# A change to a kernel

A Trainium2 kernel in Tile for eight cores. Each change is traced through the code before it is run; then its result is given, and at the end why.

## The inputs

From the reference program:

~~~python
kernel_name = 'mk_adaln_ffn_d2_seqx_r4_01d0be'
~~~

The reference program's inputs, by name, type and shape, before any split over the cores:

~~~text
x: bfloat16 [16, 256, 256]
cond_1024: bfloat16 [16, 256]
L0_cond_W: bfloat16 [256, 512]
L0_cond_b: bfloat16 [256]
L0_cond_alpha: bfloat16 [256]
L0_ffn_gate_w: bfloat16 [256, 8]
L0_ffn_gate_b: bfloat16 [8]
L0_ffn_w1: bfloat16 [8, 256, 1024]
L0_ffn_b1: bfloat16 [8, 1024]
L0_ffn_w2: bfloat16 [8, 1024, 256]
L0_ffn_b2: bfloat16 [8, 256]
L1_cond_router_w: bfloat16 [8, 256]
L1_cond_router_t_w: bfloat16 [8, 256]
L1_cond_router_bias: bfloat16 [8]
L1_cond_sw1: bfloat16 [512, 256]
L1_cond_sw3: bfloat16 [512, 256]
L1_cond_sw2: bfloat16 [256, 512]
L1_cond_rw1: bfloat16 [8, 128, 256]
L1_cond_rw2: bfloat16 [8, 256, 128]
L1_ffn_w1: bfloat16 [1024, 256]
L1_ffn_b1: bfloat16 [1024]
L1_ffn_w2: bfloat16 [256, 1024]
L1_ffn_b2: bfloat16 [256]
~~~

## The kernel

This version passes the check below. Parts that the changes do not touch are left out, as marked.

~~~python
import concourse.bass as bass
import concourse.tile as tile
from concourse import mybir
from concourse.masks import make_identity
from concourse.libnrt import PhysicalAddress, get_dma_mask_from_physical, logical_to_physical_core_id
BF = mybir.dt.bfloat16
F16 = mybir.dt.float16
F32 = mybir.dt.float32
U32 = mybir.dt.uint32
A = mybir.AluOpType
AF = mybir.ActivationFunctionType
AX = mybir.AxisListType
ET = mybir.EngineType
GROUP = [list(range(8))]
MAGIC = 12582912.0
D = 256
T = 256
NEWTON = 5
def input_shard_spec():
    s = ("core_a", "core_b", "hbm")
    return {"x": (s, None, None), "cond_1024": (s, None)}
def kernel(tc, ins, outs):
    nc = tc.nc
    with tc.sbuf_pool(name="const", bufs=1) as cp:
        K(tc, ins, outs[0], cp).run()
class K:
    def __init__(self, tc, ins, out, cp):
        self.tc, self.nc, self.ins, self.out = tc, tc.nc, ins, out
        self.cp = cp
        nc = tc.nc
        self.V, self.S, self.G, self.PE = nc.vector, nc.scalar, nc.gpsimd, nc.tensor
    def bank(self, shape, dt=F32, name="pt"):
        return self.ps.tile(shape, dt, name=name, tag="b", bufs=self.nb)
    def c(self, shape, dt, name):
        return self.cp.tile(shape, dt, name=name)
    def t(self, shape, dt, name):
        return self.tp.tile(shape, dt, name=name)
    def tc_tile(self, shape, dt, name):
        return self.tp.tile(shape, dt, name=name, bufs=1)
    def run(self):
        with self.tc.sbuf_pool(name="mw", bufs=1) as self.mw:
            self.load()
            self.nb = 2
            with self.tc.psum_pool(name="psh", bufs=1, reuse_waits="tile") as self.ps:
                self.head()
            with self.tc.psum_pool(name="psr", bufs=1, reuse_waits="tile") as self.prt:
                self.route_tiles()
                with self.tc.psum_pool(name="ps0", bufs=1, reuse_waits="tile") as self.ps, self.tc.sbuf_pool(name="rnnp", bufs=1) as self.tp:
                    self.rnn()
                self.nb = 6
                with self.tc.sbuf_pool(name="fall", bufs=1, reuse_waits="tile") as self.tp, self.tc.psum_pool(name="psf", bufs=1, reuse_waits="tile") as self.ps:
                    self.route0()
            with self.tc.sbuf_pool(name="moep", bufs=2, reuse_waits="tile") as self.tp, self.tc.psum_pool(name="ps1", bufs=1, reuse_waits="tile") as self.ps:
                with self.tc.manual_schedule(engines={ET.PE, ET.Activation, ET.DVE, ET.Pool}):
                    self.moe()
        with self.tc.sbuf_pool(name="late", bufs=1, reuse_waits="tile") as self.cp, self.tc.sbuf_pool(name="latet", bufs=3, reuse_waits="tile") as self.tp:
            self.land = self.c([128, 4, 8, D], BF, "land")
            self.pid = self.nc.partition_id()
            self.nb = 4
            with self.tc.psum_pool(name="ps2", bufs=1, reuse_waits="tile") as self.ps:
                with self.tc.manual_schedule(engines={ET.PE, ET.Activation, ET.DVE}):
                    self.cond1()
                    self.quant_x()
                    self.ffn1()
                self.store()
    def load(self):
# ... lines 67 to 82 stand in the diff
        for nm, n in [("L1_ffn_b1", 8), ("L1_ffn_b2", 2), ("L0_ffn_b1", 64), ("L0_ffn_b2", 16)]:
            nc.gpsimd.dma_start(self.vec[r0:r0 + n, :], flat(nm))
            r0 += n
        self.gw = c([128, 2, 8], BF, "gw")
        sy.dma_start(self.gw[:], ins["L0_ffn_gate_w"][:, :].rearrange("(k p) e -> p k e", p=128))
        self.gb_bc = c([128, 8], BF, "gb_bc")
        sy.dma_start(self.gb_bc[:], ins["L0_ffn_gate_b"][None, :].to_broadcast([128, 8]))
        self.w1s = mw([128, 8, 2, 1024], "w1s")
        self.w2s = mw([128, 8, 8, D], "w2s")
        self.f1 = mw([128, 8, D], "f1")
        self.f2 = mw([128, 2, 1024], "f2")
        for e in range(8):
            if e == 2:
                sy.dma_start(self.f1[:], ins["L1_ffn_w1"][:, :].rearrange("(o p) i -> p o i", p=128))
                sy.dma_start(self.f2[:], ins["L1_ffn_w2"][:, :].rearrange("(o p) i -> p o i", p=128))
            sy.dma_start(self.w1s[:, e], ins["L0_ffn_w1"][e].rearrange("(k p) f -> p k f", p=128))
            sy.dma_start(self.w2s[:, e], ins["L0_ffn_w2"][e].rearrange("(k p) f -> p k f", p=128))
        self.s13T = c([128, 2, 8, 128], BF, "s13T")
        self.s2T = c([128, 4, 2, 128], BF, "s2T")
        self.r1T = c([128, 2, 8, 128], BF, "r1T")
# ... lines 103 to 106 left out
        sy.dma_start(self.rb_bc[:], ins["L1_cond_router_bias"][None, :].to_broadcast([128, 8]))
        self.fb2_bc = c([128, D], BF, "fb2_bc")
        sy.dma_start(self.fb2_bc[:], ins["L1_ffn_b2"][None, :].to_broadcast([128, D]))
        self.rw_tok = c([8, 2, D], BF, "rw_tok")
        sy.dma_start(self.rw_tok[:, 0, :], ins["L1_cond_router_w"][:, :])
        sy.dma_start(self.rw_tok[:, 1, :], ins["L1_cond_router_t_w"][:, :])
        m2 = lambda ap: ap.rearrange("p k a b -> p k (a b)")
        sy.dma_start_transpose(m2(self.s13T[:, :, 0:4]), ins["L1_cond_sw1"][:, :])
        sy.dma_start_transpose(m2(self.s13T[:, :, 4:8]), ins["L1_cond_sw3"][:, :])
        sy.dma_start_transpose(m2(self.r1T[:]), ins["L1_cond_rw1"][:, :, :].flatten_outer_dims())
        sy.dma_start_transpose(m2(self.s2T[:]), ins["L1_cond_sw2"][:, :])
        sy.dma_start_transpose(self.r2T[:].rearrange("p a b c -> p (a b c)").unsqueeze(1), ins["L1_cond_rw2"][:, :, :].flatten_outer_dims())
    def head(self):
        c, V, S, G, PE, ident = self.c, self.V, self.S, self.G, self.PE, self.ident
        self.vecT = c([128, 98], F32, "vecT")
        act0 = c([128, 1], F32, "act0")
        V.memset(act0[:], 0.0)
        self.S.activation(act0[:], act0[:], AF.Sigmoid)
        self.wz = wz = c([128, 512], BF, "wz")
        V.memset(wz[:], 0.0)
# ... lines 127 to 135 stand in the diff
        self.nleak = c([128, 2], F32, "nleak")
        self.kleak = c([128, 4], F32, "kleak")
        self.nalpha = c([128, 2], F32, "nalpha")
        V.tensor_scalar(self.leak[:], vecT[:, 2:4], -1.0, 1.0, op0=A.mult, op1=A.add)
        V.tensor_scalar(self.kleak[:, 0:2], self.leak[:], 0.9, None, op0=A.mult)
        V.tensor_scalar(self.kleak[:, 2:4], self.leak[:], -0.9, None, op0=A.mult)
        V.tensor_scalar(self.nleak[:], vecT[:, 2:4], 1.0, -1.0, op0=A.mult, op1=A.add)
        V.tensor_scalar(self.nalpha[:], vecT[:, 2:4], -1.0, None, op0=A.mult)
        self.condb = c([128, 2, 2], BF, "condb")
        V.tensor_copy(self.condb[:].rearrange("p s c -> p (s c)"), vecT[:, 4:8])
        self.c16 = c([128, 2, 2], F16, "c16")
        V.tensor_scalar(self.c16[:].rearrange("p s c -> p (s c)"), vecT[:, 4:8], 6e4, -6e4, op0=A.min, op1=A.max)
        self.lc = c([128, 2, 2], F16, "lc")
        V.tensor_tensor(self.lc[:], self.c16[:], self.leak[:].unsqueeze(1).to_broadcast([128, 2, 2]), A.mult)
        self.xc = c([128, 2, 512], F16, "xc")
        for s in range(2):
            V.tensor_scalar(self.xc[:, :, s * T:(s + 1) * T], self.xT[:, :, s * T:(s + 1) * T], 6e4, -6e4, op0=A.min, op1=A.max)
        self.ident16 = c([128, 128], F16, "ident16")
        V.tensor_copy(self.ident16[:], ident[:])
        self.nid16 = c([128, 128], F16, "nid16")
        V.tensor_scalar(self.nid16[:], ident[:], -1.0, None, op0=A.mult)
        self.dal = c([128, 2, 128], F16, "dal")
        self.dle = c([128, 2, 128], F16, "dle")
        for k in range(2):
            G.tensor_scalar(self.dle[:, k, :], ident[:], self.leak[:, k:k + 1], 0.0, op0=A.mult, op1=A.add)
        for k in range(2):
            G.tensor_scalar(self.dal[:, k, :], ident[:], self.nalpha[:, k:k + 1], 0.0, op0=A.mult, op1=A.add)
        self.Wh16 = c([128, 2, D], F16, "Wh16")
        G.tensor_copy(self.Wh16[:], self.WT[:, 0:2, :])
    def late_consts(self):
        c, V, G, PE, ident = self.c, self.V, self.G, self.PE, self.ident
# ... lines 167 to 171 left out
        G.tensor_copy(self.sel8[:], ident[:8, :8].unsqueeze(2).to_broadcast([8, 8, 128]))
# ... lines 173 to 179 left out
        G.tensor_copy(self.sel16[:], ident[:8, :8].unsqueeze(2).to_broadcast([8, 8, 128]))
        self.iota512 = c([128, 512], F16, "iota512")
        G.iota(self.iota512[:], pattern=[[1, 512]], base=1, channel_multiplier=0, allow_small_or_imprecise_dtypes=True)
        self.iotap = c([128, 8], F32, "iotap")
        G.iota(self.iotap[:], pattern=[[128, 8]], base=1, channel_multiplier=1, allow_small_or_imprecise_dtypes=True)
        self.ones_r = c([1, 128], F32, "ones_r")
        G.memset(self.ones_r[:], 1.0)
        self.identf = c([128, 128], F32, "identf")
        G.tensor_copy(self.identf[:], ident[:])
    def gates(self, s, pg, P):
        PE = self.PE
# ... lines 191 to 197 left out
    def rnn(self):
        V, S, G, PE, t = self.V, self.S, self.G, self.PE, self.t
# ... lines 200 to 204 left out
        prs = [self.ps.tile([128, T], F32, name=f"pr{k}", tag=f"pr{k}", bufs=1) for k in range(2)]
        for s in range(2):
            z = {n: t([128, 2, T], F16, f"{n}{s}") for n in "gufqdmJ"}
            z["H"] = t([128, 2, 258], F16, f"H{s}")
            z["x"] = self.xc[:, :, s * T:(s + 1) * T]
            z["HT"] = self.HT[:, :, s * T:(s + 1) * T]
            z["pg"] = [self.ps.tile([128, 2, T], F32, name=f"pg{s}{k}", tag=f"pg{s}{k}", bufs=1) for k in range(2)]
            z["pr"] = prs
            V.tensor_copy(z["H"][:, :, 1:2], self.c16[:, s, :].unsqueeze(2))
            un.append(z)
        K2 = range(2)
        def xpart(s, it):
            z = un[s]
            for k in K2:
                for j in K2:
                    PE.matmul(z["pg"][k][:, 0, :], self.WT[:, 2 + j, k * 128:(k + 1) * 128], self.xT[:, j, s * T:(s + 1) * T], start=j == 0, stop=it == 0 and j == 1)
        def hpart(s, it):
            z = un[s]
            if it:
                for k in K2:
                    for j in K2:
                        PE.matmul(z["pg"][k][:, 0, :], self.Wh16[:, j, k * 128:(k + 1) * 128], z["H"][:, j, 1:1 + T], start=False, stop=j == 1)
        def sig(s, it, k):
            z = un[s]
            S.activation(z["g"][:, k, :], z["pg"][k][:, 0, :], AF.Sigmoid, bias=self.b0[:, k:k + 1])
        def mulu(s, it, k):
            z = un[s]
            V.tensor_tensor(z["u"][:, k, :], z["g"][:, k, :], z["x"][:, k, :], A.mult)
            if it == 0 and k == 1:
                V.tensor_tensor(z["u"][:, :, 0:1], z["u"][:, :, 0:1], self.lc[:, s, :].unsqueeze(2), A.add)
        def pre(s, it, k):
            z = un[s]
            if not it:
                return
            P = z["H"][:, k, 1:1 + T]
            if it < 3:
# ... lines 241 to 245 left out
        def tanh(s, it, k):
            z = un[s]
            dst = z["HT"] if it == LAST else z["f"]
            S.activation(dst[:, k, :], z["pg"][k][:, 1, :] if it else z["u"][:, k, :], AF.Tanh)
        def sq(s, it, k):
            z = un[s]
            if it < 3:
                S.activation(z["q"][:, k, :], z["f"][:, k, :], AF.Square)
# ... lines 254 to 260 stand in the diff
                return
            PE.matmul(z["pr"][k][:], nid16[:], z["m"][:, k, :] if it == 3 else z["H"][:, k, 2:2 + T], start=True, stop=False)
            PE.matmul(z["pr"][k][:], id16[:], (z["HT"] if it == LAST else z["f"])[:, k, :], start=False, stop=True)
        def jac(s, it, k):
            z = un[s]
            if it < 3:
                a, b = (self.kleak[:, 2 + k:3 + k], self.kleak[:, k:k + 1]) if it == 0 else (self.nleak[:, k:k + 1], self.leak[:, k:k + 1])
                (G if k else V).tensor_scalar(z["J"][:, k, :], z["q"][:, k, :], a, b, op0=A.mult, op1=A.add)
        def scan(s, it, k):
            z = un[s]
            if it == 0:
                V.tensor_tensor_scan(z["H"][:, k, 2:2 + T], z["J"][:, k, :], z["f"][:, k, :], 0.0, op0=A.mult, op1=A.add)
            elif it < 3:
                V.tensor_tensor_scan(z["d"][:, k, :], z["J"][:, k, :], z["pr"][k][:], 0.0, op0=A.mult, op1=A.add)
            else:
                V.tensor_tensor_scan(z["H"][:, k, 2:2 + T], z["J"][:, k, :], z["pr"][k][:], self.vecT[:, 4 + 2 * s + k:5 + 2 * s + k], op0=A.mult, op1=A.add)
        def add(s, it, k):
# ... lines 278 to 287 stand in the diff
                sig(*f, 0)
                sig(*f, 1)
                mulu(*f, 0)
# ... lines 291 to 322 stand in the diff
                    S.copy(self.vecT[:, 8:98], pv[:])
            f = (1, LAST)
            self.route_logits(0)
            hpart(*f)
            rpart(0, LAST, 1)
# ... lines 328 to 334 stand in the diff
            for k in K2:
# ... lines 336 to 342 stand in the diff
                rpart(*f, k)
                S.activation(un[1]["d"][:, k, :], un[1]["pr"][k][:], AF.Square, accum_out=self.res[:, 2 + k:3 + k])
    def converged(self):
        V, PE, c = self.V, self.PE, self.c
        ok = c([128, 4], F32, "okr")
        V.tensor_scalar(ok[:], self.res[:], 1e-4, None, op0=A.is_le)
        pk = self.psr[:, 448:452]
        PE.matmul(pk, self.ones[:], ok[:], start=True, stop=True)
        nok = c([128, 1], F32, "nok")
        V.tensor_reduce(nok[:], pk, AX.X, A.add)
        oki = c([128, 1], mybir.dt.int32, "oki")
        V.tensor_copy(oki[:], nok[:])
        _, v = self.nc.values_load_multi_w_load_instructions(oki[0:1, 0:1], min_val=0, max_val=512, skip_runtime_bounds_check_because="a count of 512 zeros and ones")
        return v[0]
    def slow_rnn(self):
        V, S, G, PE, t, tc = self.V, self.S, self.G, self.PE, self.tc_tile, self.tc
        H = [t([128, 2, 258], F16, f"sH{s}") for s in range(2)]
        g, u, f, q, d = (t([128, 2, T], F16, f"s{n}") for n in "gufqd")
        J = t([128, 2, T], F16, "sJ")
        for s in range(2):
            V.memset(H[s][:], 0.0)
            V.tensor_copy(H[s][:, :, 1:2], self.c16[:, s, :].unsqueeze(2))
        def sweep(s, out):
            pg = self.bank([128, 2, T], F32, "spg")
            pre = self.bank([128, 2, T], F32, "spre")
            self.gates(s, pg, H[s])
            for k in range(2):
                S.activation(g[:, k, :], pg[:, k, :], AF.Sigmoid, bias=self.b0[:, k:k + 1])
            V.tensor_tensor(u[:], g[:], self.xc[:, :, s * T:(s + 1) * T], A.mult)
            for k in range(2):
                V.scalar_tensor_tensor(pre[:, k, :], H[s][:, k, 1:1 + T], self.leak[:, k:k + 1], u[:, k, :], op0=A.mult, op1=A.add)
            S.activation(out, pre[:], AF.Tanh)
        with tc.For_i(0, T):
            for s in range(2):
                sweep(s, f[:])
                V.tensor_tensor(q[:], f[:], f[:], A.mult)
                V.tensor_tensor(u[:], f[:], H[s][:, :, 2:2 + T], A.subtract)
                for k in range(2):
                    V.tensor_scalar(J[:, k, :], q[:, k, :], self.nleak[:, k:k + 1], self.leak[:, k:k + 1], op0=A.mult, op1=A.add)
                    V.tensor_tensor_scan(d[:, k, :], J[:, k, :], u[:, k, :], 0.0, op0=A.mult, op1=A.add)
                V.tensor_tensor(H[s][:, :, 2:2 + T], H[s][:, :, 2:2 + T], d[:], A.add)
                V.tensor_scalar(H[s][:, :, 2:2 + T], H[s][:, :, 2:2 + T], 1.0, -1.0, op0=A.min, op1=A.max)
        for s in range(2):
            sweep(s, self.HT[:, :, s * T:(s + 1) * T])
    def absmax(self, i):
        V = self.V
        if i == 0:
            c = self.c
            self.sw1 = c([128, 8], F32, "sw1")
            self.sw2 = c([128, 2], F32, "sw2")
            self.am2 = c([128, 2, 4], F32, "am2")
        if i < 4:
            V.tensor_reduce(self.sw1[:, i * 2:i * 2 + 2], self.f1[:, i * 2:i * 2 + 2], AX.X, A.max, apply_absolute_value=True)
        else:
            i -= 4
            V.tensor_reduce(self.am2[:, i // 2, (i % 2) * 2:(i % 2) * 2 + 2], self.f2[:, i // 2, (i % 2) * 512:(i % 2) * 512 + 512].rearrange("p (a b) -> p a b", a=2), AX.X, A.max, apply_absolute_value=True)
    def scales(self, w):
        V, c = self.V, self.c
        if w == 0:
            self.isw = c([128, 10], F32, "isw")
            sw, isw = self.sw1, self.isw[:, 0:8]
        else:
            V.tensor_reduce(self.sw2[:], self.am2[:], AX.X, A.max)
            sw, isw = self.sw2, self.isw[:, 8:10]
        V.tensor_scalar(sw[:], sw[:], 1e-8, 1.0 / 127.0, op0=A.max, op1=A.mult)
        V.reciprocal(isw, sw[:])
    def quantise(self, i):
        G, isw = self.G, self.isw
        if i == 0:
            self.q1 = self.mw.tile([128, 8, D], BF, name="q1")
            self.q2w = self.mw.tile([128, 2, 1024], BF, name="q2w")
        q1, q2w = self.q1, self.q2w
        qt = self.t([128, 512], F32, "qt")
        if i < 4:
            for j in range(2):
                o = i * 2 + j
                G.tensor_scalar(qt[:, j * D:(j + 1) * D], self.f1[:, o, :], isw[:, o:o + 1], MAGIC, op0=A.mult, op1=A.add)
            G.tensor_scalar(q1[:, i * 2:i * 2 + 2, :].rearrange("p a b -> p (a b)"), qt[:], -MAGIC, 1.0, op0=A.add, op1=A.mult)
            if i == 3:
                self.nc.sync.dma_start_transpose(self.f1T[:].rearrange("p a b c -> p (a b) c"), q1[:].rearrange("p a b -> p (a b)"))
        else:
            o = i - 4
            sl = (slice(None), o // 2, slice((o % 2) * 512, (o % 2) * 512 + 512))
            G.tensor_scalar(qt[:], self.f2[sl], isw[:, 8 + o // 2:9 + o // 2], MAGIC, op0=A.mult, op1=A.add)
            G.tensor_scalar(q2w[sl], qt[:], -MAGIC, 1.0, op0=A.add, op1=A.mult)
            if o == 3:
                self.nc.sync.dma_start_transpose(self.f2T[:].rearrange("p a b c -> p (a b) c"), q2w[:].rearrange("p a b -> p (a b)"))
    def prep(self):
        c, S, G, PE, ident = self.c, self.S, self.G, self.PE, self.ident
# ... lines 432 to 439 left out
    def diagonals(self):
        G, c = self.G, self.c
        self.dg = c([128, 2, 2, 128], F32, "dgs")
        for j in range(2):
            for k in range(2):
                src = self.isw[:, 8 + k:9 + k] if j else self.sw2[:, k:k + 1]
# ... lines 446 to 448 left out
    def out_scales(self):
        c, S, G, PE = self.c, self.S, self.G, self.PE
        self.swb = c([128, 2, D], F32, "swb")
        pw = self.bank([128, 2, D])
        for j in range(2):
            for k in range(2):
                PE.matmul(pw[:, j, k * 128:(k + 1) * 128], self.ones[:], self.dg[:, j, k, :], start=True, stop=True)
        S.copy(self.swb[:], pw[:])
        self.b2r = c([128, D], F32, "b2r")
        G.tensor_tensor(self.b2r[:], self.swb[:, 1], self.fb2_bc[:], A.mult)
# ... lines 459 to 461 left out
    def top2(self, scores, tiles):
        V = self.V
        mx, ix, ixf, oh = tiles
# ... lines 465 to 476 left out
        self.mx = c([128, 4, 8], F32, "amx")
# ... lines 478 to 481 left out
        self.cnt = c([128, 8], F32, "cnt")
# ... lines 483 to 493 left out
    def route_half(self, s):
        V, S, PE = self.V, self.S, self.PE
# ... lines 496 to 511 left out
    def route_counts(self):
        V, PE, m = self.V, self.PE, self.m
# ... lines 514 to 518 left out
        V.tensor_copy(self.cnt[:], pc)
        PE.matmul(pr, self.upper[:], m[:], start=True, stop=False, skip_group_check=True)
        for t in range(3):
            PE.matmul(pr[:, t + 1:4, :], self.onesb[:], m[:, t, :].unsqueeze(1).to_broadcast([128, 3 - t, 8]), start=False, stop=t == 2, skip_group_check=True)
        V.scalar_tensor_tensor(self.rk1[:], pr, 1.0, m[:], op0=A.add, op1=A.mult)
    def route0(self):
        V, S, G, PE, c, nc = self.V, self.S, self.G, self.PE, self.c, self.nc
# ... lines 526 to 528 left out
        pw = self.bank([128, 512], F32, "pw")
# ... lines 530 to 538 left out
        _, self.cv = nc.values_load_multi_w_load_instructions(self.ii[0:1, 0:8], engines=[ET.PE, ET.Activation, ET.DVE], min_val=1, max_val=512, skip_runtime_bounds_check_because="clamped to the range when written")
    def slots(self):
        V = self.V
        off, pslot, pj, pos = self.slot_tiles
        V.tensor_tensor_scan(off[:], self.ones[:, 0:8], self.cnt[:], 0.0, op0=A.mult, op1=A.add)
        V.tensor_tensor(off[:], off[:], self.cnt[:], A.subtract)
        V.tensor_scalar(self.ii[:, 8:16], off[:], 0.0, 1024.0, op0=A.max, op1=A.min)
        V.tensor_tensor(pslot[:], self.rk1[:], off[:].unsqueeze(1).to_broadcast([128, 4, 8]), A.add)
        V.tensor_tensor(pj[:], self.oh[:], pslot[:].unsqueeze(1).to_broadcast([128, 2, 4, 8]), A.mult)
        V.tensor_reduce(pos[:], pj[:].rearrange("p j t e -> p (j t) e"), AX.X, A.add)
        V.tensor_copy(self.pos16[:], pos[:])
    def positions(self):
        S, PE, c = self.S, self.PE, self.c
        pp = self.bank([8, 128], F16)
        PE.transpose(pp[:], self.pos16[:], self.ident16[:])
        self.posT = c([8, 128], F16, "posT")
        S.copy(self.posT[:], pp[:])
    def positions2(self):
        S, PE, c, posT = self.S, self.PE, self.c, self.posT
        self.posbc = c([128, 2, 512], F16, "posbc")
        for j in range(2):
            pb = self.bank([128, 512])
            for t in range(4):
                PE.matmul(pb[:, t * 128:(t + 1) * 128], self.sel16[:, j * 4 + t, :], posT[:], start=True, stop=True)
            S.copy(self.posbc[:, j, :], pb[:])
    def moe(self):
        nc, V, S, G, PE, c = self.nc, self.V, self.S, self.G, self.PE, self.c
        self.x1b = c([128, 2, 512], BF, "x1b")
        yT = [self.tc_tile([128, 1536], BF, f"yT{k}") for k in range(2)]
        py = [self.ps.tile([128, 512], F32, name=f"py{k}", tag=f"y{k}", bufs=1) for k in range(2)]
# ... lines 569 to 575 stand in the diff
            eng = {"p": PE, "a": S, "v": V}[nm]
            r = eng.shape_register(e % 4)
            eng.move_shape([r], [[(1, self.cv[e])]])
            E[e][nm] = r
        def dy(e, ap, nm):
            if nm not in E[e]:
                width(e, nm)
            return ap.shape_from_register(E[e][nm])
        def onehot(e, ts):
            if ts[0] == 0:
                E[e]["OH"] = self.t([128, 4, 512], BF, "OH")
            for t in ts:
                V.tensor_scalar(dy(e, E[e]["OH"][:, t, :], "v"), dy(e, self.iota512[:], "v"), self.rk1[:, t, e:e + 1], None, op0=A.is_equal)
        def gather(e):
            xs = E[e]["xs"] = self.t([128, 2, 512], BF, "xs")
            for k in range(2):
                px = self.bank([128, 512])
# ... lines 593 to 598 left out
        def up(e, f):
# ... lines 600 to 602 left out
            ph = self.bank([128, 512])
            for k in range(2):
                PE.matmul(dy(e, ph[:], "p"), self.w1s[:, e, k, f * 128:(f + 1) * 128], dy(e, xs[:, k, :], "p"), start=k == 0, stop=k == 1)
            bcol = self.vecT[:, 18 + e * 8 + f:19 + e * 8 + f]
            if f != 4:
                S.activation(dy(e, h1[:, f, :], "a"), dy(e, ph[:], "a"), AF.Relu, bias=bcol)
            else:
                V.tensor_scalar(dy(e, h1[:, f, :], "v"), dy(e, ph[:], "v"), bcol, 0.0, op0=A.add, op1=A.max)
        def down(e, k):
            for f in range(8):
                PE.matmul(dy(e, py[k][:], "p"), self.w2s[:, e, f, k * 128:(k + 1) * 128], dy(e, E[e]["h1"][:, f, :], "p"), start=f == 0, stop=f == 7)
            bcol, dst = self.vecT[:, 82 + e * 2 + k:83 + e * 2 + k], yT[k][:, bass.ds(self.ov[e], 512)]
            if k:
# ... lines 616 to 670 stand in the diff
                for k in range(2):
                    b = h * 2 + i
                    PE.transpose(pt[:, i, k, :], yT[k][:, b * 128:(b + 1) * 128], self.ident[:])
            (S.copy if h % 2 else V.tensor_copy)(ysl[:, h * 2:h * 2 + 2], pt[:])
# ... lines 675 to 681 stand in the diff
        for t in range(4):
            for k in range(2):
                PE.matmul(pl[:, t, :], self.condbc[:, (t // 2) * 2 + k, :], self.rwT[:, 1, k, :], start=k == 0, stop=False)
            for k in range(2):
                PE.matmul(pl[:, t, :], self.x1b[:, k, t * 128:(t + 1) * 128], self.rwT[:, 0, k, :], start=False, stop=k == 1)
        sg = c([128, 4, 8], F32, "sg")
        S.activation(sg[:], pl[:], AF.Tanh, scale=0.5)
        V.tensor_scalar(sg[:], sg[:], 0.5, 0.5, op0=A.mult, op1=A.add)
        sel = c([128, 4, 8], F32, "sel")
        V.tensor_tensor(sel[:], sg[:], self.rb_bc[:].unsqueeze(1).to_broadcast([128, 4, 8]), A.add)
# ... lines 692 to 697 left out
        V.tensor_reduce(den[:], ss[:], AX.X, A.add)
# ... lines 699 to 704 left out
        V.reciprocal(rec[:], rec[:])
        V.tensor_tensor(rec[:], rec[:], ok[:], A.mult)
        bc = lambda a: a[:].unsqueeze(2).to_broadcast([128, 4, 8])
# ... lines 708 to 711 left out
    def spread(self):
        PE = self.PE
        pm = self.ps.tile([8, 512], BF, name="pm", tag="y0", bufs=1)
        for t in range(4):
            PE.transpose(pm[:, t * 128:(t + 1) * 128], self.cb[:, t, :], self.ident[:])
        cT = self.c([8, 512], BF, "cT")
        self.V.tensor_copy(cT[:], pm[:])
        self.wb = self.c([128, 8, 512], BF, "wb")
        nc = self.nc
        dr = nc.dram_tensor("cTd", [8, 512], BF)
        nc.sync.dma_start(dr[:, :], cT[:])
        for j in range(0, 8, 2):
            nc.sync.dma_start(self.wb[:, j:j + 2, :].rearrange("p a b -> p (a b)"), dr[j:j + 2, :].flatten()[None, :].to_broadcast([128, 1024]))
    def warm(self, n):
# ... lines 726 to 748 stand in the diff
        if act:
            S.activation(h[:], src, AF.Identity, scale=scale, bias=bias)
        else:
            V.tensor_scalar(h[:], src, scale, bias, op0=A.mult, op1=A.add)
        V.tensor_scalar(dst, h[:], 1024.0, 1024.0, op0=A.max, op1=A.subtract)
    def cond1(self):
        V, S, PE, c, t = self.V, self.S, self.PE, self.c, self.t
        x1b = self.x1b
        HS = c([128, 12, 512], BF, "HS")
        gl = c([128, 8, 512], BF, "gl")
        self.k1024 = c([128, 1], F32, "k1024")
# ... lines 760 to 797 stand in the diff
            for i in (10, 11):
                acc(i, k)
            V.tensor_reduce(mx2[:, k:k + 1], pys[k][:], AX.X, A.max)
        mx1 = c([128, 1], F32, "mx1")
        V.tensor_reduce(mx1[:], mx2[:], AX.X, A.max)
        self.mx1, self.pys = mx1, pys
# ... lines 804 to 817 stand in the diff
        for i in range(2):
            tt = slice((2 * h + i) * 128, (2 * h + i + 1) * 128)
            for k in range(2):
                PE.matmul(px[:, i, k * 128:(k + 1) * 128], self.xT[:, k, tt], self.ident[:], start=i == 0 and k == 0, stop=False, skip_group_check=True)
            for b in range(8):
                PE.matmul(px[:, i, :], self.OHT[:, b, tt], self.ysl[:, b].rearrange("p k d -> p (k d)"), start=False, stop=i == 1 and b == 7, skip_group_check=True)
        return lambda: V.tensor_tensor(self.x1s[:, 2 * h:2 * h + 2], px[:], self.swb[:, 1].unsqueeze(1).to_broadcast([128, 2, D]), A.mult)
    def ffn1(self):
        V, S, G, PE, c, t = self.V, self.S, self.G, self.PE, self.c, self.t
        hs = c([128, 8, 512], F32, "hs")
        h16 = c([128, 8, 512], F16, "hh")
        hb = c([128, 8, 512], BF, "hb")
# ... lines 830 to 832 left out
        G.tensor_scalar(c1[:], self.sw1[:], self.c0[:, 0:1], 1.0 / 3.0, op0=A.mult, op1=A.mult)
        G.tensor_scalar(rb1[:], self.b1s[:], self.c0[:, 1:2], 3.0, op0=A.mult, op1=A.mult)
        G.tensor_scalar(rb1[:], rb1[:], MAGIC, MAGIC, op0=A.add, op1=A.subtract)
        G.tensor_tensor(rb1[:], rb1[:], c1[:], A.mult)
        for o in range(8):
            p = self.bank([128, 512]) if o < 4 else self.ps.tile([128, 512], F32, name=f"ph{o}", tag="m", bufs=2) if o < 6 else self.ps.tile([128, 512], F32, name=f"ph{o}", tag=f"y{o - 6}", bufs=1)
            for k in range(2):
                PE.matmul(p[:], self.f1T[:, o, k, :], self.qx[:, k, :], start=k == 0, stop=k == 1)
            V.tensor_reduce(hm[:, o:o + 1], p[:], AX.X, A.max)
            S.activation(hs[:, o, :], p[:], AF.Relu, scale=c1[:, o:o + 1], bias=rb1[:, o:o + 1])
        V.tensor_tensor(hm[:], hm[:], c1[:], A.mult)
# ... lines 844 to 883 stand in the diff
    def store(self):
        nc, tc, land = self.nc, self.tc, self.land
# ... lines 886 to 906 stand in the diff
~~~

## The check

Each version is built for the chip and then run in the instruction-level simulator with its race detector on. The run must end, and the outputs must be finite and agree with the reference within bounds. A version can fail by a data race, a semaphore race, a deadlock, NaN or inf, wrong values, a read of memory that it has not written, or a refusal by the build. The simulator fills memory that was never written with NaN and refuses most reads of bytes that still belong to an earlier tile. Tile gives a tile its slot at its first write; tiles of one tag take their slots in the order in which the code first writes them, while other ready work may be reordered; a deadlock over slots is found when the kernel is built.

## Change 1, to the kernel above

~~~diff
--- before.py
+++ after.py
@@ -67,16 +67,21 @@
         nc, ins, c = self.nc, self.ins, self.c
         sy, ac = nc.sync, nc.scalar
         mw = lambda shape, name: self.mw.tile(shape, BF, name=name)
-        self.vec0 = c([8, 128], BF, "vec0")
+        self.vec0 = c([128, 8], BF, "vec0")
         self.vec = c([90, 128], BF, "vec")
         flat = lambda nm: (ins[nm][:, :].flatten() if len(ins[nm].shape) == 2 else ins[nm][:]).rearrange("(n p) -> n p", p=128)
-        ac.dma_start(self.vec0[0:2, :], flat("L0_cond_b"))
-        ac.dma_start(self.vec0[2:4, :], flat("L0_cond_alpha"))
-        ac.dma_start(self.vec0[4:8, :], flat("cond_1024"))
+        col = lambda nm: (ins[nm][:, :].flatten() if len(ins[nm].shape) == 2 else ins[nm][:]).rearrange("(n p) -> p n", p=128)
+        with nc.allow_non_contiguous_dma("a few hundred elements, one per partition"):
+            sy.dma_start(self.vec0[:, 0:2], col("L0_cond_b"))
+            ac.dma_start(self.vec0[:, 2:4], col("L0_cond_alpha"))
+            ac.dma_start(self.vec0[:, 4:8], col("cond_1024"))
         self.xT = c([128, 2, 512], BF, "xT")
-        sy.dma_start_transpose(self.xT[:], ins["x"][:, :, :].flatten_outer_dims())
         self.WT = c([128, 4, D], BF, "WT")
-        sy.dma_start_transpose(self.WT[:], ins["L0_cond_W"][:, :])
+        xf = ins["x"][:, :, :].flatten_outer_dims()
+        sy.dma_start_transpose(self.WT[:, 2:4], ins["L0_cond_W"][:, D:2 * D])
+        sy.dma_start_transpose(self.xT[:, :, 0:T], xf[0:T, :])
+        sy.dma_start_transpose(self.xT[:, :, T:2 * T], xf[T:2 * T, :])
+        sy.dma_start_transpose(self.WT[:, 0:2], ins["L0_cond_W"][:, 0:D])
         self.ident = c([128, 128], BF, "ident")
         make_identity(nc, self.ident[:])
         r0 = 0
@@ -127,9 +132,7 @@
         pw = self.bank([128, 512], F32, "pw")
         for i in range(7):
             PE.matmul(pw[:], wz[:, 0:128], wz[:], start=True, stop=True)
-        pv = self.bank([128, 8], BF)
-        PE.transpose(pv[:], self.vec0[:], ident[:8, :8])
-        V.tensor_copy(self.vecT[:, 0:8], pv[:])
+        V.tensor_copy(self.vecT[:, 0:8], self.vec0[:])
         vecT = self.vecT
         self.b0 = vecT[:, 0:2]
         self.leak = c([128, 2], F32, "leak")
@@ -254,7 +257,7 @@
         def mm(s, it):
             z = un[s]
             if it == 3:
-                V.tensor_tensor(z["m"][:], z["J"][:], z["H"][:, :, 1:1 + T], A.mult)
+                G.tensor_tensor(z["m"][:], z["J"][:], z["H"][:, :, 1:1 + T], A.mult)
         def rpart(s, it, k):
             z = un[s]
             if not it:
@@ -278,10 +281,13 @@
             z = un[s]
             if it in (1, 2):
                 V.tensor_tensor(z["H"][:, k, 2:2 + T], z["H"][:, k, 2:2 + T], z["d"][:, k, :], A.add)
-        def block(b, f):
+        def block(b, f, spare=()):
             jac(*b, 0)
             jac(*b, 1)
+            mm(*f)
             scan(*b, 0)
+            if spare:
+                self.absmax(spare[0])
             hpart(*f)
             rpart(*b, 1)
             if f[1]:
@@ -291,32 +297,37 @@
                 pre(*f, 0)
                 mulu(*f, 1)
                 pre(*f, 1)
+            else:
+                mulu(*f, 0)
+                mulu(*f, 1)
             tanh(*f, 0)
             sq(*f, 0)
             add(*b, 0)
             scan(*b, 1)
             tanh(*f, 1)
             add(*b, 1)
+            if spare:
+                self.absmax(spare[1])
             sq(*f, 1)
-            mm(*f)
             rpart(*f, 0)
             xpart(b[0], b[1] + 1)
         with self.tc.manual_schedule(engines={ET.PE, ET.Activation, ET.DVE, ET.Pool}):
             xpart(0, 0)
             xpart(1, 0)
-            for s in range(2):
-                for k in K2:
-                    sig(s, 0, k)
-                for k in K2:
-                    mulu(s, 0, k)
+            for k in K2:
+                sig(0, 0, k)
+            for k in K2:
+                mulu(0, 0, k)
             for k in K2:
                 tanh(0, 0, k)
                 sq(0, 0, k)
+            for k in K2:
+                sig(1, 0, k)
             for it in range(LAST):
-                block((0, it), (1, it))
-                block((1, it), (0, it + 1))
-                if it == 1:
+                block((0, it), (1, it), (0, 1) if it == 3 else ())
+                if it == 3:
                     self.late_consts()
+                block((1, it), (0, it + 1), (2, 3) if it == 3 else ())
                 if it == 2:
                     pv = self.prt.tile([128, 90], BF, name="pv", tag="ptk", bufs=1)
                     PE.transpose(pv[:], self.vec[:], self.ident[:90, :90])
@@ -328,7 +339,6 @@
             for k in K2:
                 sig(*f, k)
             self.route_half(0)
-            self.absmax(0)
             for k in K2:
                 mulu(*f, k)
                 pre(*f, k)
@@ -336,7 +346,7 @@
                 S.activation(un[0]["d"][:, k, :], un[0]["pr"][k][:], AF.Square, accum_out=self.res[:, k:k + 1])
             for k in K2:
                 tanh(*f, k)
-            self.absmax(1)
+            self.absmax(4)
             self.route_logits(1)
             self.route_half(1)
             for k in K2:
@@ -569,7 +579,7 @@
         OHT = self.OHT = c([128, 8, 512], BF, "OHT")
         ysl = self.ysl = c([128, 8, 2, 128], BF, "ysl")
         act1 = c([128, 1], F32, "act1")
-        S.activation(act1[:], self.cnt[:, 0:1], AF.Silu)
+        S.activation(act1[:], self.cnt[:, 0:1], AF.Gelu)
         _, self.ov = nc.values_load_multi_w_load_instructions(self.ii[0:1, 8:16], engines=[ET.Activation, ET.DVE], min_val=0, max_val=1024, skip_runtime_bounds_check_because="clamped to the range when written")
         E = [dict() for _ in range(8)]
         def width(e, nm):
@@ -616,55 +626,48 @@
                 V.tensor_scalar(dst, py[k][:], bcol, None, op0=A.add)
             else:
                 S.activation(dst, py[k][:], AF.Identity, bias=bcol)
-        def oht_pool(b):
-            G.tensor_scalar(OHT[:, b, :], self.posbc[:, 0, :], self.iotap[:, b:b + 1], 0.0, op0=A.is_equal, op1=A.add)
+        def oht(b):
             o2 = self.t([128, 512], BF, "o2")
-            G.tensor_scalar(o2[:], self.posbc[:, 1, :], self.iotap[:, b:b + 1], 0.0, op0=A.is_equal, op1=A.add)
+            V.tensor_scalar(OHT[:, b, :], self.posbc[:, 0, :], self.iotap[:, b:b + 1], None, op0=A.is_equal)
+            V.tensor_scalar(o2[:], self.posbc[:, 1, :], self.iotap[:, b:b + 1], None, op0=A.is_equal)
             G.tensor_tensor(OHT[:, b, :], OHT[:, b, :], o2[:], A.add)
-        def oht(b):
-            V.tensor_scalar(OHT[:, b, :], self.posbc[:, 0, :], self.iotap[:, b:b + 1], None, op0=A.is_equal)
-            V.scalar_tensor_tensor(OHT[:, b, :], self.posbc[:, 1, :], self.iotap[:, b:b + 1], OHT[:, b, :], op0=A.is_equal, op1=A.add)
         for k in range(2):
             PE.matmul(py[k][:], self.wz[:, 0:128], self.wz[:], start=True, stop=True)
         onehot(0, range(4))
         gather(0)
         onehot(1, range(4))
+        self.scales(0)
+        for i in range(4):
+            self.quantise(i)
         for e in range(8):
             for f in range(8):
                 up(e, f)
                 if e < 6 and f in (1, 5):
                     onehot(e + 2, (0, 1) if f == 1 else (2, 3))
-                if 1 <= e <= 6 and f == 3:
-                    self.absmax(1 + e)
                 if e == 1 and f == 4:
                     self.positions2()
-                    for b in range(5):
-                        oht_pool(b)
-                if e == 3 and f == 7:
-                    self.scales(0)
-                if e == 6 and f == 6:
-                    self.scales(1)
             if e < 7:
                 gather(e + 1)
+            else:
+                pa = [self.bank([128, 512]) for k in range(2)]
+                for k in range(2):
+                    PE.matmul(pa[k][:], self.ident[:], self.xT[:, k, :], start=True, stop=False)
             down(e, 0)
             if e == 0:
                 self.positions()
             down(e, 1)
+            if 1 <= e <= 3:
+                self.absmax(4 + e)
             if e == 3:
-                for i in range(4):
+                self.scales(1)
+                for i in range(4, 8):
                     self.quantise(i)
             if e == 5:
                 self.prep()
-            if e == 6:
-                for i in range(4, 8):
-                    self.quantise(i)
                 self.diagonals()
-            if 2 <= e < 5:
-                oht(e + 3)
-        self.warm(3)
-        pa = [self.bank([128, 512]) for k in range(2)]
-        for k in range(2):
-            PE.matmul(pa[k][:], self.ident[:], self.xT[:, k, :], start=True, stop=False)
+            for b in {2: (0,), 3: (1,), 4: (2, 3), 5: (4, 5), 6: (6, 7)}.get(e, ()):
+                oht(b)
+        self.warm(1)
         for h in range(4):
             pt = self.bank([128, 2, 2, 128], BF)
             for i in range(2):
@@ -675,7 +678,8 @@
         for k in range(2):
             for b in range(8):
                 PE.matmul(pa[k][:], ysl[:, b, k, :], OHT[:, b, :], start=False, stop=b == 7)
-            (V.tensor_copy if k else S.copy)(self.x1b[:, k, :], pa[k][:])
+            S.copy(self.x1b[:, k, 0:256 if k else 512], pa[k][:, 0:256 if k else 512])
+        V.tensor_copy(self.x1b[:, 1, 256:512], pa[1][:, 256:512])
     def route1(self):
         V, S, PE, c = self.V, self.S, self.PE, self.c
         pl = self.bank([128, 4, 8])
@@ -726,23 +730,25 @@
         pw = self.bank([128, 512])
         for i in range(n):
             self.PE.matmul(pw[:], self.wz[:, 0:128], self.wz[:], start=True, stop=True)
-    def global_max(self, mine, tag, meanwhile):
+    def step_size(self, mine, tag, floor, meanwhile):
         V, PE, c, tc = self.V, self.PE, self.c, self.tc
-        ev = c([128, 8, 1], F32, tag + "ev")
-        with tc.collective(replica_groups=GROUP, shared_outs=[ev[:]], sems=1) as cc:
-            inc = cc.remote_dma_broadcast_einops(ev[:], mine, remote_sem=cc.sems[0], repeat="R p f -> S p R f")
+        ev = c([128, 9], F32, tag + "ev")
+        self.G.memset(ev[:, 8:9], floor)
+        land = ev[:, 0:8].unsqueeze(2)
+        with tc.collective(replica_groups=GROUP, shared_outs=[land], sems=1) as cc:
+            inc = cc.remote_dma_broadcast_einops(land, mine, remote_sem=cc.sems[0], repeat="R p f -> S p R f")
             later = meanwhile()
-            cc.wait_inc(cc.sems[0], inc, acquire=[ev[:]])
+            cc.wait_inc(cc.sems[0], inc, acquire=[land])
         mx = c([128, 1], F32, tag + "mx")
-        V.tensor_reduce(mx[:], ev[:].rearrange("p r f -> p (r f)"), AX.X, A.max)
+        V.tensor_reduce(mx[:], ev[:], AX.X, A.max)
         dg = c([128, 128], F32, tag + "dg")
-        V.tensor_scalar(dg[:], self.identf[:], mx[:], None, op0=A.mult)
+        V.tensor_scalar(dg[:], self.identf[:], mx[:], 1.0 / 255.0, op0=A.mult, op1=A.mult)
         p = self.ps.tile([128, 128], F32, name=tag + "p", tag="m", bufs=2)
         PE.matmul(p[:], self.ones[:], dg[:], start=True, stop=True)
-        later()
-        g = c([128, 1], F32, tag + "g")
-        V.tensor_reduce(g[:], p[:], AX.X, A.max)
-        return g
+        g = c([128, 2], F32, tag + "g")
+        V.tensor_reduce(g[:, 0:1], p[:], AX.X, A.max)
+        V.reciprocal(g[:, 1:2], g[:, 0:1])
+        return g, later
     def rounded(self, dst, src, scale, bias, act, n):
         V, S = self.V, self.S
         h = self.t([128, 512], F16, "h16")
@@ -760,38 +766,35 @@
         self.G.memset(self.k1024[:], 1024.0)
         mx2 = c([128, 2], F32, "mx2")
         self.route1()
-        pend = []
-        for j in range(4):
-            pA = self.ps.tile([128, 512], F32, name="pA", tag="m", bufs=2)
-            pB = self.bank([128, 512])
-            for k in range(2):
-                PE.matmul(pA[:], self.s13T[:, k, j, :], x1b[:, k, :], start=k == 0, stop=k == 1)
-            for k in range(2):
-                PE.matmul(pB[:], self.s13T[:, k, 4 + j, :], x1b[:, k, :], start=k == 0, stop=k == 1)
-            a = self.t([128, 512], BF, f"act{j}")
-            S.activation(a[:], pA[:], AF.Silu)
-            pend.append((pB, a))
-        mul = lambda j: V.tensor_tensor(HS[:, 8 + j, :], pend[j][0][:], pend[j][1][:], A.mult)
-        mul(0)
-        for j in range(8):
-            if j == 2:
-                self.spread()
-                self.out_scales()
-                for i in range(1, 4):
-                    mul(i)
-            pA = self.ps.tile([128, 512], F32, name="pA", tag="m", bufs=2)
-            for k in range(2):
-                PE.matmul(pA[:], self.r1T[:, k, j, :], x1b[:, k, :], start=k == 0, stop=k == 1)
-            S.activation(gl[:, j, :], pA[:], AF.Gelu)
-        for j in range(8):
-            V.tensor_tensor(HS[:, j, :], gl[:, j, :], self.wb[:, j, :], A.mult)
-        pys = [self.ps.tile([128, 512], F32, name=f"py{k}", tag=f"y{k}", bufs=1) for k in range(2)]
         order = [8, 9, 10, 11, 0, 1, 2, 3, 4, 5, 6, 7]
         def acc(i, k):
             j = order[i]
             lhsT = self.r2T[:, j, k, :] if j < 8 else self.s2T[:, j - 8, k, :]
             PE.matmul(pys[k][:], lhsT, HS[:, j, :], start=i == 0, stop=i == 11)
-        for i in range(10):
+        for j in range(8):
+            if j == 7:
+                self.spread()
+            pA = self.bank([128, 512])
+            for k in range(2):
+                PE.matmul(pA[:], self.r1T[:, k, j, :], x1b[:, k, :], start=k == 0, stop=k == 1)
+            S.activation(gl[:, j, :], pA[:], AF.Gelu)
+        pys = [self.ps.tile([128, 512], F32, name=f"py{k}", tag=f"y{k}", bufs=1) for k in range(2)]
+        for j in range(4):
+            pA = self.ps.tile([128, 512], F32, name="pA", tag="m", bufs=2)
+            pB = self.bank([128, 512])
+            for k in range(2):
+                PE.matmul(pA[:], self.s13T[:, k, j, :], x1b[:, k, :], start=k == 0, stop=k == 1)
+            for k in range(2):
+                PE.matmul(pB[:], self.s13T[:, k, 4 + j, :], x1b[:, k, :], start=k == 0, stop=k == 1)
+            a = self.t([128, 512], BF, f"act{j}")
+            S.activation(a[:], pA[:], AF.Silu)
+            V.tensor_tensor(HS[:, 8 + j, :], pB[:], a[:], A.mult)
+            if j >= 2:
+                for k in range(2):
+                    acc(j - 2, k)
+        for j in range(8):
+            V.tensor_tensor(HS[:, j, :], gl[:, j, :], self.wb[:, j, :], A.mult)
+        for i in range(2, 10):
             for k in range(2):
                 acc(i, k)
         for k in range(2):
@@ -804,14 +807,15 @@
         self.x1s = c([128, 4, D], F32, "x1s")
     def quant_x(self):
         V, S, PE, c, t = self.V, self.S, self.PE, self.c, self.t
-        g = self.global_max(self.mx1[:], "ga", lambda: self.tokens(0))
-        self.warm(5)
-        self.c0 = c([128, 2], F32, "c0")
-        V.tensor_scalar(self.c0[:, 0:1], g[:], 3e-8, 1.0 / 255.0, op0=A.max, op1=A.mult)
-        V.reciprocal(self.c0[:, 1:2], self.c0[:, 0:1])
+        def meanwhile():
+            self.out_scales()
+            return self.tokens(0)
+        self.c0, later = self.step_size(self.mx1[:], "ga", 3e-8, meanwhile)
+        self.warm(4)
         self.qx = c([128, 2, 512], BF, "qx")
         for k in range(2):
             self.rounded(self.qx[:, k, :], self.pys[k][:], self.c0[:, 1:2], self.k1024[:] if k else 1024.0, k == 1, k)
+        later()
     def tokens(self, h):
         V, PE = self.V, self.PE
         px = self.bank([128, 2, D])
@@ -844,40 +848,38 @@
         V.tensor_tensor(hm[:], hm[:], rb1[:], A.add)
         mx2 = c([128, 1], F32, "mxh")
         V.tensor_reduce(mx2[:], hm[:], AX.X, A.max)
-        g = self.global_max(mx2[:], "gb", lambda: self.tokens(1))
-        self.warm(3)
-        s2c = c([128, 2], F32, "s2c")
-        V.tensor_scalar(s2c[:, 0:1], g[:], 1e-8, 1.0 / 255.0, op0=A.max, op1=A.mult)
-        V.reciprocal(s2c[:, 1:2], s2c[:, 0:1])
+        s2c, later = self.step_size(mx2[:], "gb", 1e-8, lambda: self.tokens(1))
+        self.warm(6)
         bb = c([128, D], F32, "bb")
         G.tensor_scalar(bb[:], self.b2r[:], s2c[:, 1:2], MAGIC, op0=A.mult, op1=A.add)
         G.tensor_scalar(bb[:], bb[:], -MAGIC, s2c[:, 0:1], op0=A.add, op1=A.mult)
         for h in range(2):
             G.tensor_tensor(self.x1s[:, 2 * h:2 * h + 2], self.x1s[:, 2 * h:2 * h + 2], bb[:].unsqueeze(1).to_broadcast([128, 2, D]), A.add)
         po = [self.bank([128, D]) for i in range(4)]
-        def quant(h):
-            cs = slice(h * 256, h * 256 + 256)
-            fin = lambda sl: V.tensor_scalar(hb[:, sl, cs], h16[:, sl, cs], 1024.0, 1024.0, op0=A.max, op1=A.subtract)
-            a, b, v = slice(0, 2), slice(2, 4), slice(4, 8)
-            for sl in (a, b):
-                S.activation(h16[:, sl, cs], hs[:, sl, cs], AF.Identity, scale=s2c[:, 1:2], bias=self.k1024[:])
-            V.tensor_scalar(h16[:, v, cs], hs[:, v, cs], s2c[:, 1:2], 1024.0, op0=A.mult, op1=A.add)
-            for sl in (a, v, b):
-                fin(sl)
+        def quant(cs):
+            for sl, act in ((slice(0, 4), 1), (slice(4, 8), 0)):
+                if act:
+                    S.activation(h16[:, sl, cs], hs[:, sl, cs], AF.Identity, scale=s2c[:, 1:2], bias=self.k1024[:])
+                else:
+                    V.tensor_scalar(h16[:, sl, cs], hs[:, sl, cs], s2c[:, 1:2], 1024.0, op0=A.mult, op1=A.add)
+            for sl in (slice(4, 8), slice(0, 4)):
+                V.tensor_scalar(hb[:, sl, cs], h16[:, sl, cs], 1024.0, 1024.0, op0=A.max, op1=A.subtract)
         def down(i):
-            for n, j in enumerate((0, 1, 4, 5, 6, 7, 2, 3)):
+            for n, j in enumerate((4, 5, 6, 7, 0, 1, 2, 3)):
                 PE.matmul(po[i][:], hb[:, j, i * 128:(i + 1) * 128], self.f2T[:, :, j, :], start=n == 0, stop=n == 7)
         def emit(i):
             tm = t([128, D], F32, "tmo")
             V.scalar_tensor_tensor(tm[:], po[i][:], s2c[:, 0:1], self.x1s[:, i], op0=A.mult, op1=A.add)
             V.tensor_tensor(self.land[:, i, 0], tm[:], self.swb[:, 0], A.mult)
-        quant(0)
+        quant(slice(0, 128))
         down(0)
+        quant(slice(128, 256))
+        later()
+        emit(0)
         down(1)
-        quant(1)
-        emit(0)
+        quant(slice(256, 512))
+        emit(1)
         down(2)
-        emit(1)
         down(3)
         emit(2)
         emit(3)
@@ -886,21 +888,22 @@
         ov = self.out[:, :, :].flatten_outer_dims().rearrange("(r t p) d -> p r t d", r=8, p=128)
         isroot = self.pid == 0
         with tc.collective(replica_groups=GROUP, shared_outs=[land[:, h, 1:8] for h in range(4)], sems=4) as cc:
-            for h in range(4):
-                for arm in tc.SwitchCoreId([ET.Pool]):
-                    me = arm.logical % 8
-                    root = arm.logical - me
-                    phys = logical_to_physical_core_id(root, arm.node_id_4, trn_type="TRN2")
-                    pa = PhysicalAddress.from_phys(phys, node_id=arm.node_id_4)
-                    if me:
+            for arm in tc.SwitchCoreId([ET.Pool]):
+                me = arm.logical % 8
+                root = arm.logical - me
+                phys = logical_to_physical_core_id(root, arm.node_id_4, trn_type="TRN2")
+                pa = PhysicalAddress.from_phys(phys, node_id=arm.node_id_4)
+                if me:
+                    for h in range(4):
                         cc.remote_dma(land[:, h, me], land[:, h, 0], remote_sem=cc.sems[h], pid=pa.pnc, routing_id=pa.rid,
                                       dma_engine_mask=get_dma_mask_from_physical(arm.pa.phys, phys))
-                    else:
-                        if h == 0:
-                            cc.wait_entry_barrier(synchronizes=[land[:, i, 1:8] for i in range(4)])
-                        n = 0
-                        for r in range(1, 8):
-                            src = logical_to_physical_core_id(root + r, arm.node_id_4, trn_type="TRN2")
-                            n += bin(get_dma_mask_from_physical(src, phys)).count("1")
+                else:
+                    cc.wait_entry_barrier(synchronizes=[land[:, h, 1:8] for h in range(4)])
+                    n = 0
+                    for r in range(1, 8):
+                        src = logical_to_physical_core_id(root + r, arm.node_id_4, trn_type="TRN2")
+                        n += bin(get_dma_mask_from_physical(src, phys)).count("1")
+                    for h in range(4):
                         cc.wait_inc(cc.sems[h], n, acquire=[land[:, h, 1:8]])
+            for h in range(4):
                 (nc.scalar if h % 2 else nc.sync).dma_start(ov[:, :, h, :], land[:, h], cond=isroot)
~~~

### Trace

1. Hunks in order.
 - load: `vec0` becomes [128, 8], filled by three column DMAs; `xT` and `WT` are filled by four transposes instead of two.
 - head: a plain copy fills `vecT[:, 0:8]`; one bank (`pv`) goes.
 - `mm` moves from DVE to Pool and earlier in `block`; `spare` runs `absmax`; unit 1's first `mulu` moves into `block`; `late_consts` moves to it == 3.
 - The rnn tail swaps `absmax(0)`, `absmax(1)` for `absmax(4)`.
 - moe: `act1` uses Gelu; `oht` is split between DVE and Pool; `scales`, `quantise`, `absmax` and `diagonals` move; `pa` is allocated before the last `down`; `x1b`'s last copies are split.
 - `global_max` becomes `step_size`: `ev` is [128, 9], and `later` is returned rather than called.
 - cond1: the r1 loop goes first and `acc` is interleaved; `out_scales` moves out to quant_x.
 - quant_x and ffn1: `later()` is called by the caller; quantisation is cut 128/128/256.
 - store: one SwitchCoreId arm set holds all four h.

2. load and head. `cond_1024` fills columns 4:8, so 512 elements give `"(n p) -> p n"` = [128, 4]; the two vectors of 256 give [128, 2] each. Column n, partition p holds element n*128+p, which is what the transpose of the [8, 128] form gave. `WT[:, 2:4]` takes W's columns 256:512, chunks 2 and 3 of the old whole transpose; `xT[:, :, 0:T]` takes tokens 0:256. All four are on the sync queue. Every byte is covered before its readers, and the copy from BF SBUF to F32 SBUF is legal on DVE.

3. rnn. Does Pool's `mm(*f)` read a finished H and J? Trip it = 2, second block: b = (1, 2), f = (0, 3). Unit 0's J came from `jac(0, 2)`, and its H from `add(0, 2, k)` in the preceding block; both precede it in code. For f = (1, 3) in `block((0, 3), (1, 3))` the last writers are `jac(1, 2)` and `add(1, 2, k)`, also earlier. `rpart(f, 0)`, the first reader of `m`, follows. Operands are F16 in SBUF, legal on Pool.
 First trip: `block((0, 0), (1, 0))` has f[1] == 0, so the new `else` runs `mulu(1, 0, 0)` and `mulu(1, 0, 1)` after the `sig(1, 0, k)` written up front, and `tanh` follows. Closed.

4. absmax. Block (0, 3) gives 0 and 1, block (1, 3) gives 2 and 3, the tail gives 4, and `self.absmax(4 + e)` for e = 1, 2, 3 gives 5, 6, 7. `absmax(0)` creates `sw1`, `sw2`, `am2` first. `scales(0)` precedes `quantise(0..3)`, with `sw1` complete. `scales(1)` at e == 3 follows `absmax(7)` and precedes `quantise(4..7)`. `diagonals` at e == 5 reads `isw` and `sw2` after that. All eight parts are present.

5. oht. Blocks come as e = 2: 0; 3: 1; 4: 2, 3; 5: 4, 5; 6: 6, 7: eight blocks. `posbc` is written at e == 1. `o2` has two slots; the third DVE write waits for Pool's first add, which waits only on earlier DVE work. No cycle.

6. moe's banks: tag "b" has six. After the last `up` at e == 7, `pa[0]`, `pa[1]`, the warm bank and four `pt` are first written, seven in all, with both `pa` live throughout. Can `pt` number 3 be stuck? The warm bank and `pt` 0 are released without needing `pt` 3, so at most two `pa` plus short-lived tiles are live. With slots taken from a free pool, the fourth `pt` takes one of those. Strict rotation would instead land on `pa[0]`, which cannot be released before `ysl` is complete; the code does not show rotation. A small risk remains.

7. cond1. `acc(0)` runs at j == 2 with HS chunk 8, `acc(1)` at j == 3 with chunk 9, then 2..9, then 10 and 11: twelve, with start at i == 0 and stop at i == 11. HS chunks 0..7 are written before `acc(4)` and later. `pm` in tag y0 is read by `cT` before `pys[0]` is first written. Closed.

8. step_size. `ev[:, 8:9]` gets the floor by a Pool memset; the eight landing columns are 0:8, disjoint from it. The reduce covers all nine, after `wait_inc` with `acquire=[land]`. The diagonal holds mx/255, and the ones matmul spreads it, so `g[:, 0:1]` is the global max(max, floor)/255, as the old clamp gave; the reciprocal is in column 1. `c0` and `s2c` keep their meaning.

9. The moved `later`. The old `global_max` called `later()` before it returned, so each caller had its half of `x1s` written from then on. In quant_x the call is now after the `rounded` loop, with no reader of `x1s` between; `x1s[:, 0:2]` is written there, with `swb` made by `out_scales` in `meanwhile`. That half closes.

10. In ffn1, `s2c, later = self.step_size(mx2[:], "gb", 1e-8, lambda: self.tokens(1))` returns with the lambda uncalled. That lambda is the sole writer of `x1s[:, 2:4]`: `V.tensor_tensor(self.x1s[:, 2 * h:2 * h + 2], px[:], ...)` with h = 1. Does anything read those bytes before `later()`? Next come the two `bb` lines, then `for h in range(2): G.tensor_tensor(self.x1s[:, 2 * h:2 * h + 2], self.x1s[:, 2 * h:2 * h + 2], bb..., A.add)`. Trip h = 0 reads `x1s[:, 0:2]`, already written. Trip h = 1 reads `x1s[:, 2:4]`. `later()` comes only after `quant(slice(0, 128))`, `down(0)` and `quant(slice(128, 256))`.

11. Could scheduling put `later` first? Dependencies follow code order: the Pool add writes the same bytes that the DVE instruction then overwrites, so the DVE instruction must wait for the add. The order is forced, and the read comes first on every schedule. `x1s` is allocated from "late" by `self.x1s = c([128, 4, D], F32, "x1s")` in cond1, with no memset shown, and its only earlier write is tokens 0:2. The bytes of 2:4 are either never written or hold what an earlier pool left there after "mw" closed. Had the run gone on, `later` would overwrite the half without `bb`, so the bias would also be missing from the last 256 tokens.

12. ffn1's banks, briefly: `px`, the warm bank, `po[0]` and `po[1]` take four; `po[2]` is first written after `later()` has released `px`. `down(0)` needs columns 0:128, `down(1)` 128:256 and the rest 256:512, each quantised first. No deadlock there.

13. store: each sender sends four pieces on `cc.sems[h]`; the root runs the entry barrier once, then waits for `n` on each semaphore with that h's acquire. The DMAs out follow. Counts are unchanged per semaphore.

14. Weighing. The bank count in step 6 is only possible and rests on rotation that is not shown. The read in step 10 is certain on every schedule and precedes any output. The forecast is a refused read of unwritten bytes of `x1s[:, 2:4]` by the Pool add; NaN on the way is the second reading of the same fault, and the missing bias the third.

Verdict before the run: it reads memory that it has not written, or goes out of bounds (chance of passing: 3 in 100).

### Result

The version read memory that it had not written, or went out of bounds.

~~~text
concourse.bass_interp.WorkerFailure: Worker process crashed during simulation: 1 (exit code 1), 2 (exit code 1), 3 (exit code 1), 5 (exit code 1), 7 (exit code 1), 8 (exit code 1)
Worker 1 raised RuntimeError: Attempt to read data for sbuf tensor x1s_1839 (id: 179) accessed memory that's potentially conflicting with
- w2s_125 (line 69, id: 14)
(The other workers' errors are in this exception's `raised`, and on stderr.)
~~~

## Trying a fix

Steps 10 and 11 found this: x1s_1839 (id 179) is read by the Pool add at h = 1 before ffn1's `later()`, over bytes of w2s_125 (id 14, made through the line 69 lambda). Only that half's add must follow `later()`, so the deferral stays.

~~~diff
--- before.py
+++ after.py
@@ -854,6 +854,7 @@
         G.tensor_scalar(bb[:], self.b2r[:], s2c[:, 1:2], MAGIC, op0=A.mult, op1=A.add)
         G.tensor_scalar(bb[:], bb[:], -MAGIC, s2c[:, 0:1], op0=A.add, op1=A.mult)
-        for h in range(2):
+        def biased(h):
             G.tensor_tensor(self.x1s[:, 2 * h:2 * h + 2], self.x1s[:, 2 * h:2 * h + 2], bb[:].unsqueeze(1).to_broadcast([128, 2, D]), A.add)
+        biased(0)
         po = [self.bank([128, D]) for i in range(4)]
         def quant(cs):
@@ -876,4 +877,5 @@
         quant(slice(128, 256))
         later()
+        biased(1)
         emit(0)
         down(1)
~~~

Each half of `x1s` is now written, then gains `bb`, then is read by `emit`: the first to read the finished sum of the second half is `emit(2)`. No tile or bank is added, and `later()` waits on nothing from Pool's second add, so no cycle appears. What remains is a fault in the last quantisation or `store`, which the crash may have hidden; the traced counts make that unlikely. Chance of passing: 88 in 100.

The patched version passed the check.

The run confirms that the crash is gone with the second half's add behind `later()`; the patched version was not run on a chip. The patch cures the fault and keeps the deferral. It gives up nothing that the change could validly have, since with the write deferred the second add can only come after it. The second half's first reader is that add, which reads what `later()` wrote; `emit(2)` is the first to read the finished sum. Another place to mend is `later()` itself, moved above the two adds, which would give up the deferral.

## Why change 1 failed

The check refuses most reads of bytes that still belong to an earlier tile, this Pool add's included, and the message names the two tiles, though not the instruction. The patch moves only the second half's add, and with that the refusal is gone. Tile keeps conflicting accesses in the order in which the code writes them, so a writer written after its reader cannot help. Before the change, `global_max` called `later()` before it returned, ahead of both adds.

A chip would be harmed too (not run): by the code, `later()` would overwrite the sum, so tokens 256:512 would lose `bb`.

The trace in hindsight. Steps 10 and 11 decided it. The message settles step 11's alternative, "never written or hold what an earlier pool left there", for the second.

Two phrases are wrong, and neither changes the verdict. Step 10's "sole writer" is too strong, because the Pool add writes the half as well, as step 11 says. Step 11's "tokens 0:2" are the tiles `x1s[:, 0:2]`, which hold tokens 0:256. Step 6's doubt, "A small risk remains", about the banks of tag "b" is settled: the build produced a program, and the patched version keeps the same allocation.

To carry over. When a helper stops calling a deferred writer and hands it back to the caller, list every read of the bytes it writes that needs its value, and every write meant to land on top of it, read-modify-writes on other engines included, and check that each stands after the new call in code order.
